# A change to a kernel

A Trainium2 kernel in raw Bass. Each change is traced through the code before it is run; then its result is given, and at the end why.

## The inputs

From the reference program:

~~~python
kernel_name = 'mk_prb_d4_jaxref_r8_2ae51d'
~~~

The reference program's inputs, by name, type and shape:

~~~text
L0_attn_x: float32 [16, 256, 128]
L0_attn_log_A: float32 [128, 64]
L0_attn_B_param: float32 [128, 64]
L0_attn_C_param: float32 [128, 64]
L0_attn_D_param: float32 [128]
L0_attn_log_dt: float32 [128]
L0_attn_ln_gamma: float32 [128]
L0_attn_ln_beta: float32 [128]
L0_attn_W_out: float32 [128, 128]
L0_attn_b_out: float32 [128]
L0_ffn_ln_scale: float32 [128]
L0_ffn_ln_bias: float32 [128]
L0_ffn_gate_w: float32 [8, 128]
L0_ffn_Wg: float32 [8, 128, 256]
L0_ffn_Wu: float32 [8, 128, 256]
L0_ffn_Wd: float32 [8, 256, 128]
L0_ffn_sWg: float32 [128, 256]
L0_ffn_sWu: float32 [128, 256]
L0_ffn_sWd: float32 [256, 128]
L1_attn_Wq: float32 [128, 128]
L1_attn_Wk: float32 [128, 128]
L1_attn_Wv: float32 [128, 128]
L1_attn_Wo: float32 [128, 128]
L1_attn_bo: float32 [128]
L1_ffn_w_gate: int32 [384, 128]
L1_ffn_w_up: int32 [384, 128]
L1_ffn_w_down: int32 [128, 384]
L2_attn_Wq: float32 [128, 128]
L2_attn_bq: float32 [128]
L2_attn_Wk: float32 [128, 128]
L2_attn_bk: float32 [128]
L2_attn_Wv: float32 [128, 128]
L2_attn_bv: float32 [128]
L2_attn_Wo: float32 [128, 128]
L2_attn_bo: float32 [128]
L2_ffn_w1_w: float32 [512, 128]
L2_ffn_w1_s: float32 [512]
L2_ffn_w2_w: float32 [512, 128]
L2_ffn_w2_s: float32 [512]
L2_ffn_h1_w: float32 [512, 512]
L2_ffn_h1_s: float32 [512]
L2_ffn_h2_w: float32 [512, 512]
L2_ffn_h2_s: float32 [512]
L2_ffn_w3_w: float32 [128, 512]
L2_ffn_w3_s: float32 [128]
L3_attn_Wq: float32 [128, 128]
L3_attn_Wk: float32 [128, 128]
L3_attn_Wv: float32 [128, 128]
L3_attn_Wo: float32 [128, 128]
L3_ffn_cn_w1: float32 [128, 128]
L3_ffn_cn_b1: float32 [128]
L3_ffn_cn_w2: float32 [128, 64]
L3_ffn_cn_b2: float32 [64]
L3_ffn_cn_w3: float32 [64, 32]
L3_ffn_cn_b3: float32 [32]
L3_ffn_cn_w4: float32 [32, 1]
L3_ffn_cn_b4: float32 [1]
L3_ffn_gc_w1: float32 [128, 64]
L3_ffn_gc_b1: float32 [64]
L3_ffn_gc_w2: float32 [64, 32]
L3_ffn_gc_b2: float32 [32]
L3_ffn_gc_w3: float32 [32, 1]
L3_ffn_gc_b3: float32 [1]
L3_ffn_adaptive_range: float32 [1]
~~~

## The kernel

This version passes the check below. Parts that the changes do not touch are left out, as marked.

~~~python
from collections import namedtuple
from contextlib import ExitStack
import concourse.bass as bass
from concourse import mybir
F32 = mybir.dt.float32
F16 = mybir.dt.float16
I32 = mybir.dt.int32
ALU = mybir.AluOpType
ACT = mybir.ActivationFunctionType
AX = mybir.AxisListType
P = 128
BATCH, SEQ, DM = 16, 256, 128
TILES = BATCH * SEQ // P
CHUNK = 512
NCH = BATCH * SEQ // CHUNK
TPC = CHUNK // P
NST = 64
NE = 8
INTER = 256
IT = INTER // P
HEADS, HD = 16, 8
# ... lines 22 to 32 left out
        self.nc, self.ctx, self.dram, self.out = nc, ctx, dram, out
        self.stage_sems = ExitStack()
        self.used = []
    def sem(self, name):
        s = self.stage_sems.enter_context(self.nc.semaphore(name))
        self.used.append(s)
        return s
# ... lines 40 to 48 left out
    def sb(self, name, shape, dt=F32, ctx=None):
        return (ctx or self.ctx).enter_context(self.nc.sbuf_tensor(name, shape, dt))
# ... lines 51 to 60 left out
HT = TILES // 2
# ... lines 62 to 76 left out
def layer0(k, ctx):
    nc, d = k.nc, k.dram
    sb = lambda name, shape, dt=F32: k.sb(name, shape, dt, ctx=ctx)
# ... lines 80 to 95 left out
    before, ones16 = sb("tokens_ahead", [P, P], F16), sb("ones16", [P, P], F16)
# ... lines 97 to 135 left out
    st, mv, std, rstd = k.st, k.mv, k.std, k.rstd
# ... lines 137 to 187 left out
    with nc.Block() as block:
# ... lines 189 to 305 left out
        def _(pool):
# ... lines 307 to 330 left out
            pool.memset(before[:], 1.0).then_inc(const, 1)
# ... lines 332 to 381 left out
        def _(act):
# ... lines 383 to 385 left out
            def copy_turned(c):
                act.wait_ge(turned, 4 * c + 4)
                act.activation(k.xT[:, c * CHUNK:(c + 1) * CHUNK], k.ps[:, OB[c % 2], :], ACT.Copy).then_inc(xT_ready, 1)
# ... lines 389 to 416 left out
            for c in range(NCH):
                at = slice(c * CHUNK, (c + 1) * CHUNK)
                act.activation(xh[:, at], k.xT[:, at], ACT.Copy).then_inc(hi_done, 1)
            act.wait_ge(chain, 4)
            act.activation(pr[:], pr[:], ACT.Exp).then_inc(exped, 1)
            def second_norm(tiles):
                for t in tiles:
                    act.activation(u[t % 2][:, t // 2, :], zt(t), ACT.Copy, scale=s2[:, t:t + 1]).then_inc(u_ready, 1)
# ... lines 425 to 466 left out
            def copy_out(q):
# ... lines 468 to 471 left out
                for b in range(TPC):
                    ins = act.activation(ysc[r][:, b, :], k.ps[:, OB[q % 2], b * P:b * P + P], ACT.Copy,
                                         scale=row_weight[:, r, b:b + 1])
# ... lines 475 to 489 left out
        def _(pe):
# ... lines 491 to 504 left out
            def turn_logits():
                for m in range(2):
                    pe.wait_ge(raw_copied[m], 1)
                    for t in range(TPC):
                        pe.matmul(lg_parts[:, m, :, t, :], raw[:, m, t * P:t * P + P], pick_rows, start=True, stop=True,
                                  skip_group_check=True)
                pe.matmul(lb, bias[:], gate[:], start=True, stop=True, skip_group_check=True).then_inc(logits_done, 1)
# ... lines 512 to 526 left out
            def kernel_sums():
# ... lines 528 to 537 left out
                for half in range(2):
                    for j in range(4):
                        o = k.ps[32 * j:32 * j + KD, KB[half], 0:SEQ].rearrange("p (c b) -> p c b", b=KD)[:, :, KD - 1]
                        row = (half * 4 + j) * KD
                        ins = pe.matmul(o, at_zero[:], d_row[:, row:row + KD], start=False, stop=True,
                                        skip_group_check=True)
                ins.then_inc(k_mm, 1)
            def ranks():
# ... lines 546 to 549 left out
                pe.matmul(totals, ones16[:], chosen[:], start=True, stop=True, skip_group_check=True).then_inc(rank_mm, 1)
            def product(bank, n, it, c):
                at = chunk(c)
                own = slice(NE * INTER + it * P, NE * INTER + it * P + P)
                hi, lo = (part[n][:, own] for part in (w_hi, w_lo))
# ... lines 555 to 576 left out
            def convolve(step):
# ... lines 578 to 582 left out
                for c in range(CH):
# ... lines 584 to 586 left out
                    ins = pe.matmul(o, u_now[:, m, c, 0:2 * BATCH], toe[w][:, c, 0:P], start=False, stop=True,
                                    skip_group_check=True)
# ... lines 589 to 635 left out
            def gate_up_rows(quad, own, it):
                a, r = quad
                n = a * 8 + (NCH + r) * IT + it
                for name, bank, free, made in (("g", GB[it], sg_ready, gate_mm), ("u", UB[it], h_ready, up_mm)):
                    pe.wait_ge(free, n + 1)
                    for b in range(TPC):
                        o, x_hi, x_lo = k.ps[:, bank, b * P:b * P + P], xqh[:, r % 2, b * P:b * P + P], xql[:, r % 2, b * P:b * P + P]
                        hi, lo = (part[name][:, sl(own[b * IT + it], P)] for part in (w_hi, w_lo))
# ... lines 644 to 673 left out
            own, = columns_of(0, 1)
# ... lines 675 to 680 left out
            with pe.Fori(0, 4) as j:
# ... lines 682 to 685 left out
                w2, w3, w4 = columns_of(j * 4 + 2, 3)
# ... lines 687 to 717 left out
        def _(dve):
# ... lines 719 to 729 left out
            def normalize(q):
# ... lines 731 to 733 left out
                for t in range(q * QT, q * QT + QT):
                    dve.tensor_scalar(zt(t), k.x[:, t, :], mv[:, t, 0:1], rstd[:, t:t + 1],
                                      ALU.subtract, ALU.mult).then_inc(z_ready, 1)
            def low_parts(m):
                for i, n in enumerate("gu"):
                    dve.wait_ge(w_hi_done, 2 * m + i + 1)
                    dve.tensor_tensor(w_lo[n][:, PARTS[m]], wg[n][:, PARTS[m]], w_hi[n][:, PARTS[m]],
                                      ALU.subtract).then_inc(w_lo_done, 1)
            n_chain = 0
            def link(ins):
                nonlocal n_chain
                n_chain += 1
                ins.then_inc(chain, 1)
                dve.wait_ge(chain, n_chain)
# ... lines 748 to 752 left out
            for q in range(XQ):
                if q + 1 < XQ:
                    statistics(q + 1)
                if q == 1:
                    dve.wait_ge(ea_done, 2)
                    dve.tensor_scalar(nr[:], ea[:], dt[:, 0:1], -1.0, ALU.mult, ALU.mult).then_inc(step, 1)
                    dve.wait_ge(ssm_in, 32)
                    dve.scalar_tensor_tensor(out=cb[:], in0=B[:], scalar=dt[:, 0:1], in1=C[:],
                                             op0=ALU.mult, op1=ALU.mult).then_inc(step, 1)
                    dve.wait_ge(gate_in, 48)
                    dve.tensor_scalar(gs[:], gate[:], ffn_scale[:, 0:1], None, ALU.mult).then_inc(prepared, 1)
                    dve.tensor_copy(bias[:], ffn_bias[:].to_broadcast([P, P])).then_inc(prepared, 1)
                normalize(q)
            dve.tensor_tensor(v2[:], rstd[:], rstd[:], ALU.mult).then_inc(v2_done, 1)
            dve.wait_ge(v2_done, 1)
            dve.tensor_tensor(v2[:], v2[:], mv[:, :, 1], ALU.mult).then_inc(v2_done, 1)
            dve.wait_ge(rate_copied, 1)
            dve.wait_ge(const, 7)
            for n in range(2):
                dve.tensor_tensor(powers[:, n], rate_T[:, 0, :].unsqueeze(2).to_broadcast([P, P // 2, KD]),
                                  lags[:, n, :].unsqueeze(1).to_broadcast([P, P // 2, KD]), ALU.mult).then_inc(arg_ready, 1)
# ... lines 774 to 784 left out
            def kernel_factors():
                dve.wait_ge(exp_done, 1)
                dve.tensor_tensor(powers[:, 0], powers[:, 0], rate_T[:, 1, :].unsqueeze(2).to_broadcast([P, P // 2, KD]),
                                  ALU.mult).then_inc(factors_ready, 1)
# ... lines 789 to 816 left out
            def slots():
# ... lines 818 to 834 left out
                for half in range(2):
                    own = pos[:, half * HT:(half + 1) * HT, :]
# ... lines 837 to 855 left out
            def fold():
                dve.wait_ge(wout_in, 16)
                dve.wait_ge(ln_in, 48)
                dve.tensor_scalar(w_beta[:], w_out[:], beta[:, 0:1], None, ALU.mult).then_inc(folded, 1)
                dve.wait_ge(folded, 1)
                dve.tensor_scalar(w_out[:], w_out[:], gamma[:, 0:1], None, ALU.mult).then_inc(folded, 1)
            def gated(m, it, n, downs):
# ... lines 863 to 866 left out
                dve.tensor_tensor(h[:, m, it, :], sg[:, it], k.ps[:, UB[it], :], ALU.mult).then_inc(h_ready, 1)
# ... lines 868 to 900 left out
            def rows_low(quad):
# ... lines 902 to 906 left out
                dve.tensor_tensor(xql[:, r % 2], k.ps[:, ROWS_B, :], xqh[:, r % 2], ALU.subtract).then_inc(q_lo, 1)
# ... lines 908 to 931 left out
            def low_part(c):
                at = slice(c * CHUNK, (c + 1) * CHUNK)
                dve.wait_ge(hi_done, c + 1)
                dve.tensor_tensor(xl[:, at], k.xT[:, at], xh[:, at], ALU.subtract).then_inc(lo_done, 1)
# ... lines 936 to 989 left out
        self.hi = k.sb(f"{tag}_hi_sb", [P, HB, 2, CHUNK], F16, ctx=ctx)
        self.lo = k.sb(f"{tag}_lo_sb", [P, HB, 2, CHUNK], F16, ctx=ctx)
# ... lines 992 to 1008 left out
def front(k, at, z_out, wq, wk, wv, aggregated):
# ... lines 1010 to 1017 left out
    hi, lo, stored = at.hi, at.lo, at.stored
# ... lines 1019 to 1047 left out
    def act_program(act):
# ... lines 1049 to 1051 left out
        def evacuate(c):
            for n, bank in enumerate((Q_B[c % 2], K_B[c % 2])):
# ... lines 1054 to 1056 left out
                act.activation(hi[:, c % HB, n, :], k.ps[:, bank, :], ACT.Copy).then_inc(hi_done, 1)
# ... lines 1058 to 1060 left out
        for c in range(NCH):
            act.wait_ge(turned, c * TPC + TPC)
            act.activation(k.xT[:, c * CHUNK:(c + 1) * CHUNK], k.ps[:, T_B[c % 2], :], ACT.Copy).then_inc(xT_ready, 1)
# ... lines 1064 to 1066 left out
    def dve_program(dve):
# ... lines 1068 to 1073 left out
        def normalize(c):
            for t in range(c * TPC, c * TPC + TPC):
                if z_out is None and t >= 8:
                    dve.wait_ge(turned, t - 7)
                dve.tensor_scalar(z_of(t), k.x[:, t, :], mv[:, t, 0:1], rstd[:, t:t + 1],
                                  ALU.subtract, ALU.mult).then_inc(z_ready, 1)
        def low_parts(c):
            for n, bank in enumerate((Q_B[c % 2], K_B[c % 2])):
# ... lines 1082 to 1084 left out
                dve.tensor_tensor(lo[:, c % HB, n, :], k.ps[:, bank, :], hi[:, c % HB, n, :],
                                  ALU.subtract).then_inc(lo_done, 1)
# ... lines 1087 to 1100 left out
    def sp_program(sp):
# ... lines 1102 to 1105 left out
        def store(c):
            sp.wait_ge(lo_done, c * 2 + 2)
            for dst, n, high, low in ((at.qs, 0, slice(0, 2), 2), (at.ks, 1, slice(0, 3, 2), 1)):
# ... lines 1109 to 1111 left out
                sp.dma_start(to[:, low, :], lo[:, c % HB, n, :]).then_inc(stored[c % HB], 16)
# ... lines 1113 to 1120 left out
def attend(k, at, first, wo, bo, st, later=None, prepare=None, filling=None, ahead=None):
    nc, tag = k.nc, at.tag
    scale = 1.0 / float(HD) ** 0.5
    BLK = [(0, 0), (1, 1), (1, 0)]
# ... lines 1125 to 1200 left out
    def pool_program(pool):
# ... lines 1202 to 1207 left out
        def copy_v(batch):
            b = b_of(batch)
            pool.wait_ge(pv_mm, b * NG + 1)
            for u in range(2):
                own = k.v[:, sl(b * 2, 2), :].rearrange("p t (a u j d) -> p (t a) u j d", u=2, j=4, d=HD)[:, :, u]
                ins = pool.tensor_copy(at.pair_columns(batch[1], u, 0, HD), own)
# ... lines 1214 to 1230 left out
    def pe_program(pe):
# ... lines 1232 to 1241 left out
        def scores(batch, g):
# ... lines 1243 to 1253 left out
            for at, keys in ((0, P), (P, SEQ)):
                for j in range(4):
                    rows = slice(32 * j, 32 * j + 32)
                    pe.matmul(k.ps[:, banks.start + j, at:at + keys], qst[m][rows, g, at:at + P], ksc[m][rows, g, 0:keys],
                              start=(at == 0), stop=False, skip_group_check=True)
            for quarter in range(4):
                for j in range(4):
                    rows, cols = slice(32 * j, 32 * j + 32), slice(32 * quarter, 32 * quarter + 32)
                    o = k.ps[:, banks.start + j, 0:3 * P].rearrange("p (n t) -> p n t", t=P)[:, 0:3:2, cols]
                    to = SHIFT + 32 * (j - quarter)
                    ins = pe.matmul(o, k.shifted16[rows, to:to + P], k.mask_qk[rows, :, rows], start=False,
                                    stop=(quarter == 3), skip_group_check=True)
            ins.then_inc(s_mm, 1)
        def scores_T(batch, g, block):
            h, m = batch
            qt, kt = BLK[block]
# ... lines 1270 to 1277 left out
            pe.matmul(o, kst[m][:, g, kt * P:kt * P + P], qbl[m][:, g, :, qt * P:qt * P + P],
                      start=True, stop=True).then_inc(t_mm, 1)
        def values(batch, g):
# ... lines 1281 to 1285 left out
            for j in range(4):
                o = k.ps[32 * j:32 * j + 32, PV_B, 0:SEQ]
                pe.matmul(o[:, P:SEQ], va[m][:, 1, 4 * g + j, :], p1[:, g, j, :], start=(g % 2 == 0), stop=False,
                          skip_group_check=True)
                ins = pe.matmul(o, va[m][:, 0, 4 * g + j, :], p0[:, g, j, :], start=False, stop=(g % 2 == 1),
                                skip_group_check=True)
# ... lines 1292 to 1365 left out
    def act_program(act):
# ... lines 1367 to 1369 left out
        def step(new, mid, old, done):
# ... lines 1371 to 1384 left out
            for g in range(NG):
# ... lines 1386 to 1389 left out
                else:
                    b = b_of(old)
                    for n, (qt, kt) in enumerate(BLK):
# ... lines 1393 to 1397 left out
                        dst = p0[:, g, :, qt * P:qt * P + P] if kt == 0 else p1[:, g, :, :]
                        act.activation(dst, k.ps[:, turn_bank(old, g * 3 + n), :].rearrange("p (j q) -> p j q", j=4),
                                       ACT.Exp, scale=scale).then_inc(p_ready, 1)
        steps(act, step)
    def dve_program(dve):
# ... lines 1403 to 1419 left out
        def normalize(batch):
# ... lines 1421 to 1426 left out
            dve.tensor_tensor(cn[:].rearrange("p t (h d) -> p (t h) d", d=HD), ct[:, :, 0:HD],
                              rden[:].unsqueeze(2).to_broadcast([P, 2 * HEADS, HD]), ALU.mult).then_inc(norm_done, 1)
# ... lines 1429 to 1460 left out
def dequantize(pool, k, made):
    for n, name in enumerate(("f1_gate", "f1_up", "f1_down")):
        full = k.w[name][:].bitcast(F32)
        pool.tensor_scalar(full, k.w[name][:], 1.0 / 127.0, None, ALU.mult).then_inc(made, 1)
        if name in k.f1_hi:
# ... lines 1466 to 1468 left out
            pool.tensor_tensor(k.f1_lo[name][:], full, k.f1_hi[name][:], ALU.subtract)
class FirstChunk:
    def __init__(self, k, at, made):
# ... lines 1472 to 1474 left out
        self.xh, self.xl = at.hi[:, 0], at.hi[:, 1]
    def high_part(self, act):
        for m in range(HB):
            act.wait_ge(self.at.stored[m], (NCH - m + HB - 1) // HB * 64)
        act.activation(self.xh[:, 0, :], self.k.xT[:, 0:CHUNK], ACT.Copy).then_inc(self.xh_done, 1)
    def low_part(self, dve):
        dve.wait_ge(self.xh_done, 1)
        dve.tensor_tensor(self.xl[:, 0, :], self.k.xT[:, 0:CHUNK], self.xh[:, 0, :], ALU.subtract).then_inc(self.xl_done, 1)
    def products(self, pe, t, m):
        k, at = self.k, slice(t * P, t * P + P)
        for bank, name, made in ((t, "f1_gate", self.gate_mm), (KT1 + t, "f1_up", self.up_mm)):
            hi, lo = k.f1_hi[name][:, at], k.f1_lo[name][:, at]
            pe.matmul(k.ps[:, bank, :], hi, self.xh[:, m, :], start=True, stop=False)
            pe.matmul(k.ps[:, bank, :], hi, self.xl[:, m, :], start=False, stop=False)
            pe.matmul(k.ps[:, bank, :], lo, self.xh[:, m, :], start=False, stop=True).then_inc(made, 1)
# ... lines 1490 to 1499 left out
def ffn1(k, own, attention, later, norm, st):
# ... lines 1501 to 1503 left out
    down_mm, added, stats_done = k.sem("f1_down"), k.sem("f1_add"), k.sem("f1_stats")
    own.exponentials, own.exponentials_made = attention.p_ready, 2 + BATCH * 12
    gate_mm, up_mm, xh_done, xl_done, xh, xl = own.gate_mm, own.up_mm, own.xh_done, own.xl_done, own.xh, own.xl
    sg = k.sb("f1_sg", [P, KT1, CHUNK], ctx=st)
    h = k.sb("f1_h_sb", [P, 2, KT1, CHUNK], ctx=st)
# ... lines 1509 to 1530 left out
    def pool_program(pool):
# ... lines 1532 to 1537 left out
        for n, name in enumerate(L2_SPLIT):
            hi, lo, full = flat(k.w_hi[name]), flat(k.w_lo[name]), flat(w[name])
            pool.tensor_copy(hi, full).then_inc(hi_made, 1)
            pool.wait_ge(hi_made, n + 1)
            pool.tensor_tensor(lo, full, hi, ALU.subtract).then_inc(parts_made, 1)
    def pe_program(pe):
        def gated(c, following):
# ... lines 1545 to 1548 left out
            for t in range(KT1):
                pe.wait_ge(h_ready, i * KT1 + t + 1)
                own.products(pe, t, c[1])
        def down(c):
            i = c[0] * 2 + c[1]
            pe.wait_ge(h_ready, KT1 + i * KT1 + KT1)
            pe.wait_ge(added, i + 1)
            pe.wait_ge(attention.x_added, 1 + BATCH)
            for t in range(TPC):
                for kt in range(KT1):
                    ins = pe.matmul(k.ps[:, 6 + c[1], t * P:t * P + P], h[:, c[1], kt, t * P:t * P + P], wd[:, kt, :],
                                    start=(kt == 0), stop=(kt == KT1 - 1))
# ... lines 1561 to 1566 left out
    def act_program(act):
        def high_part(c):
            act.activation(xh[:, c[1], :], k.xT[:, sl((c[0] * 2 + c[1]) * CHUNK, CHUNK)], ACT.Copy).then_inc(xh_done, 1)
# ... lines 1570 to 1585 left out
    def dve_program(dve):
        dve.sem_inc(h_ready, KT1)
        dve.sem_inc(added, 2)
        def low_part(c):
            i = c[0] * 2 + c[1]
            dve.wait_ge(xh_done, i + 1)
            dve.tensor_tensor(xl[:, c[1], :], k.xT[:, sl(i * CHUNK, CHUNK)], xh[:, c[1], :],
                              ALU.subtract).then_inc(xl_done, 1)
        def gated(c, following):
            i = c[0] * 2 + c[1]
            dve.wait_ge(added, i + 1)
            for t in range(KT1):
                dve.wait_ge(sg_ready, i * KT1 + t + 1)
                dve.wait_ge(up_mm, i * KT1 + t + 1)
                dve.tensor_tensor(h[:, c[1], t, :], sg[:, t, :], k.ps[:, KT1 + t, :], ALU.mult).then_inc(h_ready, 1)
                if t == 0 and following is not None:
                    low_part(following)
        def down(c):
# ... lines 1604 to 1606 left out
            dve.tensor_tensor(xs, xs, k.ps[:, 6 + c[1], :].rearrange("p (t c) -> p t c", c=P),
                              ALU.add).then_inc(added, 1)
            dve.wait_ge(added, i + 3)
# ... lines 1610 to 1628 left out
    return FeedForward(pool_program, pe_program, act_program, dve_program, sp_program, added, parts_made)
HID2 = 512
KT2 = HID2 // P
WIN = 3
class Norm:
    def __init__(self, k):
        self.k = k
        self.aggregated, self.std_done, self.rstd_done = k.sem("n2_aggr"), k.sem("n2_std"), k.sem("n2_rstd")
        self.z_ready, self.turned, self.hi_done, self.lo_done = (k.sem(f"n2_{n}") for n in ("z", "turned", "hi", "lo"))
    def place(self, ctx):
        self.xh, self.xl = (self.k.sb(f"f2_x_{n}", [P, BATCH * SEQ], F16, ctx=ctx) for n in ("hi", "lo"))
    def tiles(self, half):
        return slice(half * TILES // 2, (half + 1) * TILES // 2)
# ... lines 1642 to 1650 left out
    def normalize(self, dve, c, m):
        k = self.k
        dve.wait_ge(self.turned, TPC * c + TPC)
        for t in range(TPC):
            at = sl(c * TPC + t, 1)
            dve.tensor_scalar(k.z8[:, m * TPC + t, :], k.x[:, at, :].rearrange("p a d -> p (a d)"),
                              k.mv[:, at, 0:1].rearrange("p a d -> p (a d)"), k.rstd[:, at],
                              ALU.subtract, ALU.mult).then_inc(self.z_ready, 1)
# ... lines 1659 to 1667 left out
    def low_part(self, dve, c, bank):
        dve.wait_ge(self.hi_done, c + 1)
        at = sl(c * CHUNK, CHUNK)
        dve.tensor_tensor(self.xl[:, at], self.k.ps[:, bank, :], self.xh[:, at], ALU.subtract).then_inc(self.lo_done, 1)
def layer2(k, norm, before, kk, v, st):
    nc, w, xh, xl = k.nc, k.w, norm.xh, norm.xl
    prep, scaled = k.sem("l2_prep"), k.sem("l2_w3_and_bias")
    q_mm, copied, pj_ready, s_mm = k.sem("w_qkv"), k.sem("w_copied"), k.sem("w_pj"), k.sem("w_s")
    m_cp, mx_step, d_ready, e_ready = k.sem("w_m"), k.sem("w_mx"), k.sem("w_d"), k.sem("w_e")
    pj_hi_done, pj_lo_done = k.sem("w_pj_hi"), k.sem("w_pj_lo")
    tail_step, y_ready = k.sem("w_tail"), k.sem("w_y")
    a_mm, sg_ready, h_ready = k.sem("f2_a"), k.sem("f2_sg"), k.sem("f2_h")
    hi1_done, lo1_done = k.sem("f2_h1_hi"), k.sem("f2_h1_lo")
    b_mm, g1_done, hi2_done, lo2_done = k.sem("f2_b"), k.sem("f2_g1"), k.sem("f2_h2_hi"), k.sem("f2_h2_lo")
# ... lines 1682 to 1689 stand in the diff
    q = k.sb("w_q_sb", [P, 2, SEQ], ctx=st)
    pj = k.sb("w_pj_sb", [P, WIN, 2, SEQ], ctx=st)
    mx = k.sb("w_mx_sb", [P, 2, SEQ], ctx=st)
    pj_hi, pj_lo = (k.sb(f"w_pj_{part}", [P, WIN, CHUNK], F16, ctx=st) for part in ("hi", "lo"))
    spare = k.sb("f2_spare", [1, 1], ctx=st)
    e = k.sb("w_e_sb", [P, WIN, 2, SEQ], ctx=st)
    den = k.sb("w_den", [P, 2, SEQ], ctx=st)
    rden = k.sb("w_rden", [P, 2, SEQ], ctx=st)
    y = k.sb("w_y_sb", [P, CHUNK], ctx=st)
    def bank(n):
        return k.ps[:, n, :].rearrange("p (b t) -> p b t", b=2)
    def shifted(a, j):
        return a[:, :, WIN - 1 - j:WIN - 1 - j + SEQ]
    def pool_program(pool):
# ... lines 1704 to 1715 stand in the diff
        pe.sem_inc(c_mm, 4)
        pe.sem_inc(d_mm, 1)
        pe.wait_ge(before.parts_made, 1 + len(L2_SPLIT))
        def chunk(i, m, last):
            at = sl(i * CHUNK, CHUNK)
            def product(bank, hi, lo, x_hi, x_lo, first, last):
                pe.matmul(k.ps[:, bank, :], hi, x_hi, start=first, stop=False)
                pe.matmul(k.ps[:, bank, :], hi, x_lo, start=False, stop=False)
                return pe.matmul(k.ps[:, bank, :], lo, x_hi, start=False, stop=last)
            def from_x(bank, name, t):
                hi, lo = (part[name][:, t * P:t * P + P] for part in (k.w_hi, k.w_lo))
                return product(bank, hi, lo, xh[:, at], xl[:, at], True, True)
            def hidden(name, h_hi, h_lo, t, kt):
                hi, lo = (part[name][:, kt, t * P:t * P + P] for part in (k.w_hi, k.w_lo))
                return product(t, hi, lo, h_hi[:, kt, :], h_lo[:, kt, :], kt == 0, kt == KT2 - 1)
            def gate_up(t):
                if t < 2:
                    pe.wait_ge(g2_done, i * 4 + 4)
# ... lines 1734 to 1740 left out
            pe.wait_ge(before.added, 2 + NCH)
# ... lines 1742 to 1747 left out
            def head_sums():
                pe.wait_ge(copied, i * 3 + 3)
                for j in range(WIN):
# ... lines 1751 to 1754 left out
            ORDER = [(t, kt) for t in (0, 1) for kt in range(KT2 - 1)] + [(0, KT2 - 1), (1, KT2 - 1)]
            ORDER += [(t, kt) for t in (2, 3) for kt in range(KT2)]
            for n, (t, kt) in enumerate(ORDER):
                if n == 2 * KT2:
                    head_sums()
                    if not last:
                        pe.wait_ge(x_added, i + 1)
                        norm.turn(pe, i + 1, OUT_B, 1 - m)
                if kt == 0 and t < 2:
                    pe.wait_ge(h_ready, 2 + i * 4 + 3 + t)
                pe.wait_ge(lo1_done, i * 4 + kt + 1)
                ins = hidden("h1", h1_hi, h1_lo, t, kt)
                if kt == KT2 - 1:
                    ins.then_inc(b_mm, 1)
            for t, kt in ORDER:
                pe.wait_ge(lo2_done, i * 4 + max(t, kt) + 1)
# ... lines 1771 to 1785 stand in the diff
                                start=False, stop=True, skip_group_check=True)
            ins.then_inc(d_mm, 1)
        with pe.Fori(0, NCH // 2 - 1) as pair:
            for m in range(2):
                chunk(pair * 2 + m, m, False)
        for m in range(2):
            chunk(NCH - 2 + m, m, m == 1)
    def act_program(act):
        act.sem_inc(g2_done, 4)
        act.wait_ge(prep, 2)
        def chunk(i, m, last):
            def take(n, dst, b):
                act.wait_ge(q_mm, i * 3 + n + 1)
                act.activation(dst, bank(W_B[n]), ACT.Identity, bias=w[b][:, 0:1]).then_inc(copied, 1)
            def silu(t):
                act.wait_ge(a_mm, i * 8 + 2 * t + 1)
                act.wait_ge(h_ready, i * 4 + t + 1)
                act.activation(sg[:, t % 2, :], k.ps[:, t % 2, :], ACT.Silu,
                               scale=w["s1"][:, t:t + 1]).then_inc(sg_ready, 1)
            def high_part(t):
                act.wait_ge(h_ready, 2 + i * 4 + t + 1)
                act.wait_ge(b_mm, i * 4 + 4)
                act.activation(h1_hi[:, t, :], h1[:, t, :], ACT.Copy).then_inc(hi1_done, 1)
# ... lines 1809 to 1811 left out
            take(1, kk[:, :, WIN - 1:], "a2bk")
# ... lines 1813 to 1815 left out
            take(2, v[:, :, WIN - 1:], "a2bv")
# ... lines 1817 to 1822 left out
            for j in range(WIN):
# ... lines 1824 to 1826 left out
            act.wait_ge(s_mm, 3 + i * 3 + 1)
            act.wait_ge(d_ready, i + 1)
            act.activation(mx[:], bank(W_B[0]), ACT.Copy).then_inc(m_cp, 1)
            if not last:
                norm.high_part(act, i + 1, OUT_B)
            for t in range(KT2):
                act.wait_ge(b_mm, 4 + i * 4 + t + 1)
                act.wait_ge(c_mm, i * 4 + 4)
                act.activation(h2[:, t, :], k.ps[:, t, :], ACT.Gelu, scale=w["hs1"][:, t:t + 1]).then_inc(g1_done, 1)
                act.activation(h2_hi[:, t, :], k.ps[:, t, :], ACT.Gelu,
                               scale=w["hs1"][:, t:t + 1]).then_inc(hi2_done, 1)
            act.wait_ge(d_ready, 1 + i + 1)
            act.activation(e[:], e[:], ACT.Exp, scale=scale).then_inc(e_ready, 1)
# ... lines 1840 to 1845 stand in the diff
                chunk(pair * 2 + m, m, False)
        for m in range(2):
            chunk(NCH - 2 + m, m, m == 1)
    def dve_program(dve):
        dve.sem_inc(pj_ready, 3)
        dve.sem_inc(h_ready, 2)
        dve.sem_inc(d_ready, 1)
        dve.sem_inc(y_ready, 1)
        dve.sem_inc(x_added, 1)
        dve.wait_ge(prep, 2)
        def chunk(i, m, last):
            n = 0
            def link(ins):
                nonlocal n
                n += 1
                ins.then_inc(tail_step, 1)
                dve.wait_ge(tail_step, i * TLS + n)
            def gated(t):
                dve.wait_ge(sg_ready, i * 4 + t + 1)
                dve.wait_ge(a_mm, i * 8 + 2 * t + 2)
                dve.scalar_tensor_tensor(out=h1[:, t, :], in0=k.ps[:, 2 + t % 2, :], scalar=w["s2"][:, t:t + 1],
                                         in1=sg[:, t % 2, :], op0=ALU.mult, op1=ALU.mult).then_inc(h_ready, 1)
            def low_part1(t):
                dve.wait_ge(hi1_done, i * 4 + t + 1)
                dve.tensor_tensor(h1_lo[:, t, :], h1[:, t, :], h1_hi[:, t, :], ALU.subtract).then_inc(lo1_done, 1)
            def low_part2(t):
# ... lines 1872 to 1877 stand in the diff
            low_part1(0)
            gated(2)
            low_part1(1)
            gated(3)
            low_part1(2)
            low_part1(3)
            dve.wait_ge(copied, i * 3 + 2)
            dve.wait_ge(s_mm, i * 3 + 3)
            for j in range(WIN):
                dve.tensor_tensor(pj[:, j], q[:], shifted(kk, j), ALU.mult).then_inc(pj_ready, 1)
            for j in range(WIN):
                dve.wait_ge(pj_hi_done, i * 3 + j + 1)
                dve.tensor_tensor(pj_lo[:, j, :], pj[:, j].rearrange("p b t -> p (b t)"), pj_hi[:, j, :],
                                  ALU.subtract).then_inc(pj_lo_done, 1)
# ... lines 1892 to 1895 left out
            for j in (1, 2):
                dve.tensor_tensor(mx[:, :, j:], mx[:, :, j:], bank(W_B[j])[:, :, j:], ALU.max).then_inc(mx_step, 1)
                dve.wait_ge(mx_step, i * MXS + j)
            for j in range(WIN):
                ins = dve.tensor_tensor(e[:, j], bank(W_B[j]), mx[:], ALU.subtract)
            ins.then_inc(d_ready, 1)
            if not last:
                norm.low_part(dve, i + 1, OUT_B)
            dve.wait_ge(c_mm, i * 4 + 4)
            for t in range(KT2):
                low_part2(t)
            dve.wait_ge(e_ready, i + 1)
            dve.memset(e[:, 1, :, 0:1], 0.0)
            link(dve.memset(e[:, 2, :, 0:2], 0.0))
# ... lines 1910 to 1923 stand in the diff
            dve.tensor_tensor(xs, xs, k.ps[:, OUT_B, :].rearrange("p (t c) -> p t c", c=P),
                              ALU.add).then_inc(x_added, 1)
            dve.wait_ge(x_added, 1 + i + 1)
            for t in range(TPC):
                dve.bn_stats(k.st[:, sl(i * TPC + t, 1), :], k.x[:, sl(i * TPC + t, 1), :])
        with dve.Fori(0, NCH // 2 - 1) as pair:
            for m in range(2):
                chunk(pair * 2 + m, m, False)
        for m in range(2):
            chunk(NCH - 2 + m, m, m == 1)
    return Programs(pool_program, pe_program, act_program, dve_program, None)
def layer2_weights(k, c, weight, everywhere, column):
    d = k.dram
# ... lines 1937 to 1945 left out
    for n, s in (("s1", "w1_s"), ("s2", "w2_s"), ("hs1", "h1_s"), ("hs2", "h2_s")):
        weight(c, n, [P, KT2], d[f"f2_{s}"])
    for n in ("h1", "h2"):
        weight(c, n, [P, KT2, HID2], d[f"f2_{n}T"].rearrange("(t p) o -> p t o", p=P))
    weight(c, "w3", [P, KT2, DM], d["f2_w3T"].rearrange("(t p) o -> p t o", p=P))
L2_SPLIT = ("a2q", "a2k", "a2v", "w1", "w2", "h1", "h2")
def layer2_parts(k, c):
    k.heads16 = k.sb("w_heads16", [P, P], F16, ctx=c)
    for part, name in ((k.w_hi, "hi"), (k.w_lo, "lo")):
        for n in L2_SPLIT:
            part[n] = k.sb(f"w_{name}_{n}", list(k.w[n].shape), F16, ctx=c)
# ... lines 1957 to 1959 left out
GT = GC * TPC
class Coupling:
    def __init__(self, k, ctx):
# ... lines 1963 to 1966 left out
        self.g1_done, self.g2_done, self.g3_done = ([k.sem(f"c_g{n}_done{g}") for g in G] for n in (1, 2, 3))
# ... lines 1968 to 1971 left out
        self.h1, self.h2, self.t3 = (k.sb(f"g_{n}", [P, BATCH], ctx=ctx) for n in ("h1", "h2", "t"))
    def bank(self, g, n):
        return self.k.ps[:, 4 * g + n, :]
    def chunk(self, g, c):
        return self.k.xT[:, (g * GC + c) * CHUNK:(g * GC + c + 1) * CHUNK]
# ... lines 1977 to 1980 left out
    def layer1_gelu(self, act, g, y, c):
        act.wait_ge(self.l1_mm[g], y * GC + c + 1)
        act.activation(self.g1[g][:, c, :], self.bank(g, c), ACT.Gelu, bias=self.k.w["cb1"][:, 0:1]).then_inc(self.g1_done[g], 1)
# ... lines 1984 to 1989 left out
def net_constants(pool, k, net, first):
    w, made = k.w, net.prepared
    pool.tensor_scalar(k.alpha[:], w["ar"][:], 0.3, None, ALU.mult).then_inc(made, 1)
    pool.tensor_scalar(k.hb4[:], w["cb4"][:], 0.5, None, ALU.mult).then_inc(made, 1)
    pool.tensor_scalar(k.hgb[:], w["gb3"][:], 0.5, None, ALU.mult).then_inc(made, 1)
    pool.tensor_scalar(k.nalpha[:], w["ar"][:], -0.3, None, ALU.mult).then_inc(made, 1)
    pool.wait_ge(first.xT_ready, NCH)
    own = BATCH // 2
    sums = k.z8[:].rearrange("p a b -> p (a b)").rearrange("p (b t) -> p b t", b=own)
    n = 4
    for half in range(2):
        tokens = k.xT[:, half * own * SEQ:(half + 1) * own * SEQ].rearrange("p (b t) -> p b t", b=own)
# ... lines 2002 to 2012 left out
        pool.tensor_tensor(net.mean[:, half * own:(half + 1) * own], sums[:, :, 0], sums[:, :, 1], ALU.add).then_inc(made, 1)
        n += 1
    pool.wait_ge(made, n)
    pool.tensor_scalar(net.mean[:], net.mean[:], 1.0 / SEQ, None, ALU.mult).then_inc(made, 1)
    assert n + 1 == PREPARED
PREPARED = 21
def coupling(k, net, attention, z, st):
# ... lines 2020 to 2023 left out
    g1_done, g2_done, g3_done, back_done = net.g1_done, net.g2_done, net.g3_done, net.back_done
# ... lines 2025 to 2028 left out
    HT = GT // 2
# ... lines 2030 to 2038 left out
    def pe_program(pe):
        def net_product(n):
            inner = (net.mean, net.h1, net.h2)[n]
# ... lines 2042 to 2062 left out
        def layer3(g, y):
            pe.wait_ge(g2_done[g], y * 2 + 2)
# ... lines 2065 to 2097 left out
    def act_program(act):
        def net_activation(n):
            act.wait_ge(net.net_mm, n + 1)
            o = bank(1, 2)[:, n * BATCH:(n + 1) * BATCH]
            if n < 2:
                act.activation((net.h1, net.h2)[n][:], o, ACT.Gelu, bias=w[f"gb{n + 1}"][:, 0:1]).then_inc(net.net_act, 1)
            else:
                act.wait_ge(net.prepared, 4)
                act.activation(net.t3[:], o, ACT.Tanh, bias=k.hgb[:, 0:1], scale=0.5).then_inc(net.net_act, 1)
# ... lines 2107 to 2109 left out
        def layer2(g, y, p):
            act.wait_ge(l2_mm[g], y * 2 + p + 1)
            act.activation(g2[g][:, p, :], bank(g, p), ACT.Gelu, bias=w["cb2"][:, 0:1]).then_inc(g2_done[g], 1)
        def layer3(g, y):
            act.wait_ge(l3_mm[g], y + 1)
            act.activation(g3[g][:], bank(g, 2), ACT.Gelu, bias=w["cb3"][:, 0:1]).then_inc(g3_done[g], 1)
        def tanh(g, y):
            act.wait_ge(l4_mm[g], y + 1)
            act.activation(tn[g][:].rearrange("p (c t) -> p t c", c=GC),
                           bank(g, 3)[:, 0:GT].rearrange("p (t c) -> p t c", c=GC), ACT.Tanh,
                           bias=k.hb4[:, 0:1], scale=0.5).then_inc(tanh_done[g], 1)
# ... lines 2121 to 2141 left out
    def dve_program(dve):
        def betas():
            dve.wait_ge(net.net_act, 3)
            dve.tensor_scalar(beta[:], net.t3[:], 0.7, None, ALU.mult).then_inc(beta_made, 1)
            dve.wait_ge(beta_made, 1)
            dve.tensor_scalar(beta[:], beta[:], w["ar"][:, 0:1], 0.1, ALU.mult, ALU.add).then_inc(beta_made, 1)
            dve.wait_ge(beta_made, 2)
            dve.tensor_scalar(k.nbeta[:], beta[:], -1.0, None, ALU.mult).then_inc(beta_made, 1)
            dve.wait_ge(beta_made, 3)
            dve.wait_ge(net.prepared, 4)
        def factors(g, y):
            dve.wait_ge(tanh_done[g], y + 1)
            for s, (alpha, b) in enumerate(((k.alpha, beta), (k.nalpha, k.nbeta), (k.alpha, beta))):
                dve.scalar_tensor_tensor(out=cs[g][:, :, s].rearrange("p (b h) -> p b h", h=2),
                                         in0=tn[g][:].rearrange("p (b h) -> p b h", h=2), scalar=alpha[:, 0:1],
                                         in1=b[:, g * 2 * GC:(g + 1) * 2 * GC].unsqueeze(2).to_broadcast([P, 2 * GC, 2]),
                                         op0=ALU.mult, op1=ALU.add).then_inc(factor[g], 1)
            dve.wait_ge(factor[g], y * 3 + 3)
        def twisted(g, y, h):
            at, own = slice(g * GT + h * HT, g * GT + h * HT + HT), slice(h * HT, h * HT + HT)
            for dst, src, s in ((0, 64, 0), (64, 0, 1)):
                dve.tensor_tensor(prod[g][:, own, dst:dst + 64].rearrange("p n (s d) -> p n s d", s=2),
                                  z[:, at, src:src + 64].rearrange("p n (s d) -> p n s d", s=2),
                                  cs[g][:, own, s:s + 2].unsqueeze(3).to_broadcast([P, HT, 2, 32]),
                                  ALU.mult).then_inc(turned[g], 1)
            dve.wait_ge(turned[g], y * 4 + h * 2 + 2)
            if y == LAST:
                dve.wait_ge(x_plus[g], 1)
                dve.tensor_tensor(k.x[:, at, :], k.x[:, at, :], prod[g][:, own, :], ALU.add).then_inc(x_final, 1)
            else:
                dve.tensor_tensor(z[:, at, :], z[:, at, :], prod[g][:, own, :], ALU.add).then_inc(out_ready[g], 1)
# ... lines 2173 to 2178 left out
    def pool_program(pool):
        for g in G:
            at = slice(g * GT, g * GT + GT)
# ... lines 2182 to 2258 left out
def layer1(k, l2):
    w = k.w
    k.spare = k.sb("spare", [1, 1], ctx=l2)
    k.f1_hi, k.f1_lo = ({n: k.sb(f"{n}_{part}", [P, HID1], F16, ctx=l2) for n in ("f1_gate", "f1_up")}
                        for part in ("hi", "lo"))
# ... lines 2264 to 2285 left out
    k.sb("f1_x_parts", [P, 4, CHUNK], F16, ctx=l2)
    layer2_parts(k, l2)
    norm.place(l2)
    kk, v = (k.sb(f"w_{n}_sb", [P, 2, WIN - 1 + SEQ], ctx=l2) for n in "kv")
# ... lines 2290 to 2328 left out
def build(nc, dram, out):
    with ExitStack() as ctx:
        k = Program(nc, ctx, dram, out)
        k.ps = ctx.enter_context(nc.psum_tensor("banks", [P, 8, 512], F32))
        k.x = k.sb("x_res", [P, TILES, DM])
        k.xT = k.sb("xnT", [P, BATCH * SEQ])
        k.ident, k.shifted16 = k.sb("ident", [P, P]), k.sb("shifted_ident16", [P, P + 2 * SHIFT], F16)
        k.mask_qk = k.sb("mask_qk", [P, 2, P], F16)
        k.eps = k.sb("eps", [P, 1])
        k.zero16 = k.sb("zero16", [P, ZEROS], F16)
        k.st, k.mv = k.sb("ln_stats", [P, TILES, 6]), k.sb("ln_mv", [P, TILES, 2])
# ... lines 2340 to 2342 left out
        k.stacked = {tag: tuple(nc.dram_tensor(f"{tag}_{n}_stacked", (P, ROWS, BATCH, SEQ), F16).ap() for n in "qk")
                     for tag in ("at1", "at3")}
        k.w, k.loads, k.w_hi, k.w_lo = {}, [], {}, {}
        def weight(c, name, shape, src, dt=F32):
            k.w[name] = k.sb("w_" + name, shape, dt, ctx=c)
# ... lines 2348 to 2417 left out
~~~

## The check

Each version is built for the chip and then run in the instruction-level simulator with its race detector on. The run must end, and the outputs must be finite and agree with the reference within bounds. A version can fail by a data race, a semaphore race, a deadlock, NaN or inf, wrong values, a read of memory that it has not written, or a refusal by the build. The simulator fills memory that was never written with NaN and refuses most reads of bytes that still belong to an earlier tile.

## Change 1, to the kernel above

~~~diff
--- before.py
+++ after.py
@@ -1682,8 +1682,12 @@
     c_mm, g2_done, d_mm, x_added = k.sem("f2_c"), k.sem("f2_g2"), k.sem("f2_d"), k.sem("f2_x")
     OUT_B, W_B = 4, (5, 6, 7)
     scale = 1.0 / float(HD) ** 0.5
-    MXS, TLS = 2, 10
-    h1, h2, h3 = (k.sb(f"f2_h{n}", [P, KT2, CHUNK], ctx=st) for n in (1, 2, 3))
+    MXS, TLS, EVS = 2, 5, 5
+    h1, h2 = (k.sb(f"f2_h{n}", [P, KT2, CHUNK], ctx=st) for n in (1, 2))
+    h3 = k.xT[:, 0:KT2 * CHUNK].rearrange("p (t n) -> p t n", t=KT2)
+    w3_hi, w3_lo = (k.sb(f"w_{part}_w3", [P, KT2, DM], F16, ctx=st) for part in ("hi", "lo"))
+    h3_hi, h3_lo = (k.sb(f"f2_h3_{part}", [P, KT2, CHUNK], F16, ctx=st) for part in ("hi", "lo"))
+    hi3_done, lo3_done, ev_done = k.sem("f2_h3_hi"), k.sem("f2_h3_lo"), k.sem("w_ev")
     h1_hi, h1_lo, h2_hi, h2_lo = (k.sb(f"f2_h{n}_{part}", [P, KT2, CHUNK], F16, ctx=st)
                                   for n in (1, 2) for part in ("hi", "lo"))
     sg = k.sb("f2_sg_sb", [P, 2, CHUNK], ctx=st)
@@ -1704,12 +1708,30 @@
         pool.memset(kk[:, :, 0:WIN - 1], 0.0).then_inc(prep, 1)
         pool.memset(v[:, :, 0:WIN - 1], 0.0).then_inc(prep, 1)
         pool.tensor_tensor(w["w3"][:], w["w3"][:], w["s3"][:].unsqueeze(1).to_broadcast([P, KT2, DM]),
-                           ALU.mult).then_inc(scaled, 1)
-        for c in range(NCH):
+                           ALU.mult).then_inc(prep, 1)
+        def add_bias(c):
             pool.wait_ge(norm.z_ready, c * TPC + TPC)
             xc = k.x[:, c * TPC:c * TPC + TPC, :]
             pool.tensor_tensor(xc, xc, w["a2bo"][:].unsqueeze(1).to_broadcast([P, TPC, DM]),
                                ALU.add).then_inc(scaled, 1)
+        add_bias(0)
+        pool.wait_ge(prep, 3)
+        pool.wait_ge(before.added, 2 + NCH)
+        pool.tensor_copy(w3_hi[:], w["w3"][:]).then_inc(prep, 1)
+        pool.wait_ge(prep, 4)
+        pool.tensor_tensor(w3_lo[:], w["w3"][:], w3_hi[:], ALU.subtract).then_inc(scaled, 1)
+        def weighted_values(c):
+            pool.wait_ge(copied, c * 3 + 3)
+            pool.wait_ge(tail_step, c * TLS + 3)
+            for j in range(WIN):
+                pool.tensor_tensor(e[:, j], e[:, j], shifted(v, j), ALU.mult).then_inc(ev_done, 1)
+            for j in (1, 2):
+                pool.wait_ge(ev_done, c * EVS + 2 + j)
+                pool.tensor_tensor(e[:, 0], e[:, 0], e[:, j], ALU.add).then_inc(ev_done, 1)
+        for c in range(NCH):
+            if c + 1 < NCH:
+                add_bias(c + 1)
+            weighted_values(c)
     def pe_program(pe):
         pe.sem_inc(s_mm, 3)
         pe.sem_inc(b_mm, 4)
@@ -1771,15 +1793,21 @@
                 ins = hidden("h2", h2_hi, h2_lo, t, kt)
                 if kt == KT2 - 1:
                     ins.then_inc(c_mm, 1)
-            pe.wait_ge(scaled, 1)
+            pe.wait_ge(scaled, 2)
             pe.wait_ge(x_added, i + 1)
             if not last:
                 pe.wait_ge(norm.lo_done, i + 2)
             for kt in range(KT2):
-                pe.wait_ge(g2_done, 4 + i * 4 + kt + 1)
+                pe.wait_ge(hi3_done, i * 4 + kt + 1)
                 for t in range(TPC):
-                    pe.matmul(k.ps[:, OUT_B, t * P:t * P + P], h3[:, kt, t * P:t * P + P], w["w3"][:, kt, :],
-                              start=(kt == 0 and t == 0), stop=False, skip_group_check=True)
+                    o, own = k.ps[:, OUT_B, t * P:t * P + P], slice(t * P, t * P + P)
+                    pe.matmul(o, h3_hi[:, kt, own], w3_hi[:, kt, :], start=(kt == 0 and t == 0), stop=False,
+                              skip_group_check=True)
+                    pe.matmul(o, h3_hi[:, kt, own], w3_lo[:, kt, :], start=False, stop=False, skip_group_check=True)
+                pe.wait_ge(lo3_done, i * 4 + kt + 1)
+                for t in range(TPC):
+                    pe.matmul(k.ps[:, OUT_B, t * P:t * P + P], h3_lo[:, kt, t * P:t * P + P], w3_hi[:, kt, :],
+                              start=False, stop=False, skip_group_check=True)
             pe.wait_ge(y_ready, 1 + i + 1)
             for t in range(TPC):
                 ins = pe.matmul(k.ps[:, OUT_B, t * P:t * P + P], y[:, t * P:t * P + P], w["a2o"][:],
@@ -1840,6 +1868,7 @@
             for t in range(KT2):
                 act.wait_ge(c_mm, 4 + i * 4 + t + 1)
                 act.wait_ge(d_mm, i + 1)
+                act.activation(h3_hi[:, t, :], k.ps[:, t, :], ACT.Gelu, scale=w["hs2"][:, t:t + 1]).then_inc(hi3_done, 1)
                 act.activation(h3[:, t, :], k.ps[:, t, :], ACT.Gelu, scale=w["hs2"][:, t:t + 1]).then_inc(g2_done, 1)
         with act.Fori(0, NCH // 2 - 1) as pair:
             for m in range(2):
@@ -1872,6 +1901,10 @@
                 dve.wait_ge(g1_done, i * 4 + t + 1)
                 dve.wait_ge(hi2_done, i * 4 + t + 1)
                 dve.tensor_tensor(h2_lo[:, t, :], h2[:, t, :], h2_hi[:, t, :], ALU.subtract).then_inc(lo2_done, 1)
+            def low_part3(t):
+                dve.wait_ge(g2_done, 4 + i * 4 + t + 1)
+                dve.wait_ge(hi3_done, i * 4 + t + 1)
+                dve.tensor_tensor(h3_lo[:, t, :], h3[:, t, :], h3_hi[:, t, :], ALU.subtract).then_inc(lo3_done, 1)
             dve.wait_ge(b_mm, i * 4 + 4)
             gated(0)
             gated(1)
@@ -1910,14 +1943,14 @@
             link(dve.tensor_tensor(den[:], e[:, 0], e[:, 1], ALU.add))
             link(dve.tensor_tensor(den[:], den[:], e[:, 2], ALU.add))
             link(dve.reciprocal(rden[:], den[:]))
-            for j in range(WIN):
-                link(dve.tensor_tensor(e[:, j], e[:, j], shifted(v, j), ALU.mult))
-            link(dve.tensor_tensor(e[:, 0], e[:, 0], e[:, 1], ALU.add))
-            link(dve.tensor_tensor(e[:, 0], e[:, 0], e[:, 2], ALU.add))
+            for t in range(KT2 - 1):
+                low_part3(t)
+            dve.wait_ge(ev_done, i * EVS + EVS)
             dve.wait_ge(d_mm, i + 1)
             link(dve.tensor_tensor(y[:].rearrange("p (b t) -> p b t", b=2), e[:, 0], rden[:], ALU.mult))
             dve.sem_inc(y_ready, 1)
             assert n == TLS
+            low_part3(KT2 - 1)
             dve.wait_ge(d_mm, 1 + i + 1)
             dve.wait_ge(scaled, 1 + i + 1)
             xs = k.x[:, sl(i * TPC, TPC), :]
~~~

### Trace

1. The hunks, in order.
- Names: TLS goes from 10 to 5 and EVS=5 is new. h3 becomes a view of k.xT[:, 0:2048]. New buffers are w3_hi/w3_lo, h3_hi/h3_lo (all F16) and semaphores hi3_done, lo3_done, ev_done.
- Pool: the w3 scaling increments prep instead of scaled. w3 is split. The biases interleave with a new weighted_values, which works on e.
- PE: waits for scaled 2. Three F16 products per (kt, t) replace one F32 product into OUT_B (bank 4).
- ACT: an extra Gelu into h3_hi. DVE: low_part3 is new.
- DVE tail: five links go away and a wait on ev_done comes in.

2. Space and names. F32 h3 [P,4,512] returns 8192 B per partition. h3_hi and h3_lo take 4096 B each, w3_hi and w3_lo 1024 B each. Net growth is 2048 B, and the total cannot be formed from the printed lines. "w_hi_w3" does not collide with layer2_parts, because "w3" is not in L2_SPLIT. xT has 4096 columns, so 0:2048 with t=4 gives n=512, which is the old shape. Three more semaphores are taken; their total is also not visible.

3. prep and scaled. Pool increments prep for kk, v and scaled w3, giving 1, 2, 3. ACT and DVE wait for 2, and one engine makes these increments in order, so 2 means both memsets. add_bias(0) brings scaled to 1. `pool.wait_ge(prep, 3)` precedes the copy of w3. The copy brings prep to 4, `pool.wait_ge(prep, 4)` precedes the subtraction, and w3_lo brings scaled to 2. add_bias(1) gives 3 and add_bias(7) gives 9. DVE chunk 0 waits for 2 (bias 0 included), chunk 3 for 5 (bias 3 gives 5), chunk 7 for 9. PE's wait for 2 covers w3_hi and w3_lo.

4. Could w3_hi land on bytes that the earlier stage still uses? It is in the stage context, and its placement over older buffers is not shown. `pool.wait_ge(before.added, 2 + NCH)` holds the copy until added is 10, when all eight ffn1 down products have been added. That wait depends only on ffn1's own work, so it adds no cycle. The moved offsets of the other stage buffers, `spare` apart, are written behind layer 2's PE products, which follow ffn1's last PE reads.

5. tail_step. The DVE links per chunk are now: memset e2 (1), den (2), den (3), reciprocal (4), y (5). `assert n == TLS` holds with 5. Pool waits for c*5+3: 3, 18 for c=3, 38 for c=7. At that value both den additions have read e, and the memsets of e[:,1] and e[:,2] come before. The reciprocal reads only den, so Pool writing e beside it is harmless.

6. ev_done, chunk 0. Three multiplies give 3. j=1 waits for 0+2+1=3, its add gives 4; j=2 waits for 4, its add gives 5. DVE waits for 5. For c=3 the numbers are 18, 19, 20; for c=7 they are 38, 39, 40. Each cross-instruction dependency inside Pool has its wait, and all operands are SBUF, legal for GpSimd. DVE's next rewrite of e[:, j] comes after its ev_done wait.

7. v is now read by Pool. Is it written? `pool.wait_ge(copied, c * 3 + 3)` covers ACT's third take, and the first two columns are Pool's own memset, already covered by the prep waits. Can ACT overwrite v for chunk i+1 too early? The lines before `take(2, v...)` are left out. y_ready and the last tail_step of a chunk both follow the ev_done wait, so a guard on either still protects v. A hard-coded intermediate tail_step value would not. The seed `dve.sem_inc(y_ready, 1)` is not needed by PE's `1 + i + 1`, which is consistent with another wait for i+1. This stays a residual doubt, not a finding.

8. Can Pool's new order deadlock? weighted_values(0) sits behind add_bias(1), which needs z_ready 8. DVE chunk 0 calls norm.low_part(1) ahead of the ev_done wait. That needs hi_done 2, thus chunk 1 transposed, thus chunk 1 normalized. z_ready 8 is therefore reached before DVE can block on ev_done. For c=6 the same argument uses chunk 7, and for c=7 there is no add_bias. The cycle does not form.

9. low_part3 against ACT. g2_done is seeded with 4, so t=0 of chunk 0 waits for 5, the first h3 write; chunk 3, t=2 waits for 19; chunk 7, t=3 for 36. hi3_done is unseeded: 1, 15, 32. These match one increment per t. low_part3(0..2) stand before y: do they need y? ACT's h3 needs c_mm of this chunk and d_mm i+1, the previous chunk's product. PE's c_mm needs lo2_done, made earlier on DVE. Neither needs y. low_part3(3) follows y, and PE waits for lo3_done i*4+4 before y_ready; DVE supplies both in that order without waiting on PE in between.

10. Reuse of h3, h3_hi and h3_lo. ACT writes after `act.wait_ge(d_mm, i + 1)`, which with seed 1 is the end of chunk i-1's products. PE had waited for all four lo3_done there, so DVE had read h3 and PE had read h3_hi. h3_lo of chunk i is written only after g2_done, behind that same d_mm wait.

11. The xT alias. ffn1 reads xT on ACT and DVE. The first h3 write follows c_mm, which follows DVE's lo2, later than DVE's ffn1 program; DVE's low_part there waits for ACT's reads through `xh_done`, so the same chain covers them. Layer 2's norm takes its high and low parts from a PSUM bank, not xT. The next stage's xT writes on ACT follow turned tiles whose z DVE makes after its last low_part3. Any user in the left-out lines cannot be judged.

12. PSUM. Bank t is now read by ACT twice, h3_hi first and then h3 with g2_done. The later one's completion covers the earlier on a strict FIFO, and `pe.wait_ge(g2_done, i * 4 + 4)` guards the next gate_up. In OUT_B only kt=0, t=0 starts. The Trainium skill's PSUM page states that such a start clears the bits of the whole bank over the written quadrants. Regions t=1..3 then overwrite at their first hi×hi and add after that; t=0 adds hi×lo to its own hi×hi. The final y product adds and carries d_mm. Bank 4 is still guarded by x_added i+1 and norm.lo_done i+2.

13. Values. hi×hi + hi×lo + lo×hi omits only lo×lo, the same split as h1 and h2. w3 is scaled before splitting, and h3 is scaled inside the Gelu. Weighted values are the same multiplies and adds in the same order, moved to Pool. The y multiply reads e[:, 0] after ev_done and rden after link 4.

14. Weighing. No printed line shows a fault. The riskiest new access is Pool's in-place rewrite of e while DVE is in the tail; `pool.wait_ge(tail_step, c * TLS + 3)` and `dve.wait_ge(ev_done, i * EVS + EVS)` close it on both sides. Residual risks are the unseen guard of v, the 2 KiB growth and an unseen user of xT. The forecast is a pass.

Verdict before the run: it passes the check (chance of passing: 82 in 100).

### Result

The version passed the check. It also gave the right result on a Trainium2 chip.

## Why change 1 passed

A near version failed with a data race:

~~~text
RaceCondition: Single-core race (core 0)
WRITE(w_hi_w3) without proper synchronization with prior op READ(f1_h_sb) which is PE instruction #4417, but this WRITE is only synchronized with PE instructions through #4340.
Prior Instruction I-6686 :  PE Matmult out=[dt.float32@banks_set+3584:[[4096, 128], [1, 128]]] in=[dt.float32@w_f1_down_set+256:[[384, 128], [1, 128]], dt.float32@f1_h_sb_set+2560:[[3072, 128], [1, 128]]] start_tensor_calc=False stop_tensor_calc=True tile_size=(128, 128) tile_position=(0, 0) 
Current Instruction I-5040 :  PL TensorCopy wait:S[l2_prep]>=3 out=[dt.float16@w_hi_w3_set:[[512, 128], [1, 512]]] in=[dt.float32@w_w3_set:[[512, 128], [1, 512]]]  update:S[l2_prep]++1
~~~

From that version to this one:

~~~diff
--- before.py
+++ after.py
@@ -1710,8 +1710,4 @@
         pool.tensor_tensor(w["w3"][:], w["w3"][:], w["s3"][:].unsqueeze(1).to_broadcast([P, KT2, DM]),
                            ALU.mult).then_inc(prep, 1)
-        pool.wait_ge(prep, 3)
-        pool.tensor_copy(w3_hi[:], w["w3"][:]).then_inc(prep, 1)
-        pool.wait_ge(prep, 4)
-        pool.tensor_tensor(w3_lo[:], w["w3"][:], w3_hi[:], ALU.subtract).then_inc(scaled, 1)
         def add_bias(c):
             pool.wait_ge(norm.z_ready, c * TPC + TPC)
@@ -1719,4 +1715,10 @@
             pool.tensor_tensor(xc, xc, w["a2bo"][:].unsqueeze(1).to_broadcast([P, TPC, DM]),
                                ALU.add).then_inc(scaled, 1)
+        add_bias(0)
+        pool.wait_ge(prep, 3)
+        pool.wait_ge(before.added, 2 + NCH)
+        pool.tensor_copy(w3_hi[:], w["w3"][:]).then_inc(prep, 1)
+        pool.wait_ge(prep, 4)
+        pool.tensor_tensor(w3_lo[:], w["w3"][:], w3_hi[:], ALU.subtract).then_inc(scaled, 1)
         def weighted_values(c):
             pool.wait_ge(copied, c * 3 + 3)
@@ -1727,5 +1729,4 @@
                 pool.wait_ge(ev_done, c * EVS + 2 + j)
                 pool.tensor_tensor(e[:, 0], e[:, 0], e[:, j], ALU.add).then_inc(ev_done, 1)
-        add_bias(0)
         for c in range(NCH):
             if c + 1 < NCH:
@@ -1793,5 +1794,5 @@
                 if kt == KT2 - 1:
                     ins.then_inc(c_mm, 1)
-            pe.wait_ge(scaled, 1)
+            pe.wait_ge(scaled, 2)
             pe.wait_ge(x_added, i + 1)
             if not last:
~~~

The easiest place to break was the new Pool write to `w3_hi`. The near version's message shows those bytes overlap ffn1's `h`. A `WRITE(w_hi_w3)` by I-5040 met a `READ(f1_h_sb)` by I-6686, a `w_f1_down` matmul and PE instruction #4417. The write was ordered with PE only through #4340.

In that version the copy stood behind `pool.wait_ge(prep, 3)` alone. Pool's own increments raise `prep`, so that wait says nothing about ffn1's down products.

This version adds `pool.wait_ge(before.added, 2 + NCH)` before the copy. `added` is seeded with 2 and each of the 8 chunks' residual adds gives one, so 10 means DVE has added every down product from PSUM. DVE's wait for `down_mm` is likely in the left-out lines. `w3_lo` is written later on Pool, so it is covered too.

`add_bias(0)` now runs first and takes `scaled` to 1. `w3_lo` takes it to 2, hence `pe.wait_ge(scaled, 2)`.

The deciding rule, that a write into reused bytes must be ordered after the last read by the earlier owner, comes from the message. The original kernel had no `w3_hi`; it scaled `w3` in place.

The trace in hindsight. The forecast was right. Step 4 decided it: it asked whether `w3_hi` lands on the earlier stage's bytes and closed this with the `before.added` wait for 10. The message confirms the overlap that the step could not see.

Step 9 is false in "DVE supplies both in that order". PE waits for `lo3_done` i*4+4 and then `y_ready`, but DVE runs `dve.sem_inc(y_ready, 1)` before `low_part3(KT2 - 1)`. This is harmless, since PE needs both counts anyway and `low_part3(KT2 - 1)` waits only for ACT's `g2_done` and `hi3_done`, which need neither of PE's two waits.

The pass settles, for the build and the simulator, the doubts of steps 2, 7 and 11: the space total, the guard before `take(2, v...)` and other users of xT. Those steps rested on left-out lines. The other recounted numbers hold.

To carry over. When a change adds a stage-local buffer written early by an engine that took no part in the earlier stage's last reads, check for a wait on those reads, not only on the new data's own inputs. If the write's place among other increments of a semaphore moves, recount the consumer's wait.
